# A change to a kernel

A Trainium2 kernel in Tile for eight cores. Each change is traced through the code before it is run; then its result is given, and at the end why.

## The inputs

From the reference program:

~~~python
kernel_name = 'mk_macaron_d1_jaxref_r8_037da5'
~~~

The reference program's inputs, by name, type and shape, before any split over the cores:

~~~text
L0_attn_hidden_states: bfloat16 [16, 256, 128]
L0_attn_W_qkv: bfloat16 [128, 512]
L0_attn_W_g: bfloat16 [128, 256]
L0_attn_W_proj: bfloat16 [256, 128]
L0_attn_decay: bfloat16 [8]
L0_ffn_Wq: bfloat16 [128, 128]
L0_ffn_bq: bfloat16 [128]
L0_ffn_Wk: bfloat16 [128, 128]
L0_ffn_bk: bfloat16 [128]
L0_ffn_Wv: bfloat16 [128, 128]
L0_ffn_bv: bfloat16 [128]
L0_ffn_Wo: bfloat16 [128, 128]
L0_ffn_bo: bfloat16 [128]
L0_ffn_router_w: bfloat16 [128, 1]
L0_ffn_router_b: bfloat16 [1]
L0_ffn_W1: bfloat16 [4, 128, 512]
L0_ffn_b1: bfloat16 [4, 512]
L0_ffn_W2: bfloat16 [4, 512, 128]
L0_ffn_b2: bfloat16 [4, 128]
L0_ffn_ln1_g: bfloat16 [128]
L0_ffn_ln1_b: bfloat16 [128]
L0_ffn_ln2_g: bfloat16 [128]
L0_ffn_ln2_b: bfloat16 [128]
~~~

## The kernel

This version passes the check below.

~~~python
import numpy as np
import ml_dtypes
from concourse import mybir
from concourse.libnrt import PhysicalAddress, get_dma_mask_from_physical, logical_to_physical_core_id
BF = mybir.dt.bfloat16
F32 = mybir.dt.float32
I32 = mybir.dt.int32
ALU = mybir.AluOpType
ACT = mybir.ActivationFunctionType
POOL = mybir.EngineType.Pool
SHARD = ("core_a", "core_b", "hbm")
EPS = 1e-5
NB = 2
def input_shard_spec():
    return {"L0_attn_hidden_states": (SHARD, None, None)}
def _bf16_consts():
    eye = np.eye(128)
    cst = np.eye(128)
    cst[:, 127] = 0.0
    cst[127, :127] = -1.0
    cst[127, 127] = 0.0
    row0 = np.zeros((128, 128))
    row0[0, :] = 1.0
    blk = np.kron(np.eye(4), np.full((32, 32), 1.0 / 32))
    kmask = np.zeros((128, 4, 256))
    rmask = np.zeros((128, 2, 256))
    for d in range(128):
        kmask[d, (d // 8) % 4, :] = 1.0
        rmask[d, (d // 16) % 2, :] = 1.0
    e127 = np.zeros((128, 128))
    e127[0, 127] = 1.0
    parts = [eye, cst, row0, blk, np.zeros((128, 128)), e127, kmask.reshape(128, -1), rmask.reshape(128, -1)]
    return np.concatenate(parts, axis=1).astype(ml_dtypes.bfloat16)
def _f32_consts():
    half = 64
    base_scale = (np.arange(0, 128, 2, dtype=np.float64) + 0.4 * 128) / (1.4 * 128)
    pos = np.arange(256, dtype=np.float64)
    scale = base_scale[None, :] ** (pos[:, None] / 512.0)
    inv_freq = 1.0 / 10000.0 ** (np.arange(half, dtype=np.float64) / half)
    ang = pos[:, None] * inv_freq[None, :]
    sin, cos = np.sin(ang), np.cos(ang)
    rep = lambda a: np.repeat(a, 2, axis=1).T
    cq, sq = rep(cos * scale) * 0.25, rep(sin * scale) * 0.25
    ck, sk = rep(cos / scale), rep(sin / scale)
    s = np.arange(128)[:, None]
    t = np.concatenate([np.arange(256), np.arange(128)])[None, :]
    diff = t - s
    expo = np.maximum(diff, 0).astype(np.float64)
    causal = (diff >= 0).astype(np.float64)
    rot = np.concatenate([cq, ck, sq, sk], axis=1)
    return rot.astype(np.float32), np.concatenate([expo, causal], axis=1).astype(np.float32)
def kernel(tc, ins, outs):
    nc = tc.nc
    out = outs[0]
    g = lambda n: ins["L0_" + n]
    pe, ve, sc, po = nc.tensor, nc.vector, nc.scalar, nc.gpsimd
    rot_np, dec_np = _f32_consts()
    cb_d = nc.inline_tensor(_bf16_consts(), name="cb_const")
    rot_d = nc.inline_tensor(rot_np, name="rot_const")
    dec_d = nc.inline_tensor(dec_np, name="dec_const")
    with (
        tc.sbuf_pool(name="cst", bufs=1) as cp,
        tc.sbuf_pool(name="wrk", bufs=2) as wp,
        tc.psum_pool(name="psb", bufs=2) as pb,
        tc.psum_pool(name="pss", bufs=4) as pss,
    ):
        nm = [0]
        def ct(shape, dt, name):
            return cp.tile(shape, dt, name=name)
        def wt(shape, dt, name, bufs=None):
            return wp.tile(shape, dt, name=name, tag=name, bufs=bufs)
        def sm(shape=(128, 512), dt=F32):
            nm[0] += 1
            return pss.tile(list(shape), dt, name=f"sm{nm[0]}", tag="sm")
        def big(shape=(128, 1024)):
            nm[0] += 1
            return pb.tile(list(shape), F32, name=f"bg{nm[0]}", tag="big")
        sc.preload_act_table_set("natural_log_exp_and_others")
        xin = ct([128, NB, 2, 128], BF, "xin")
        cb = ct([128, 6 * 128 + 1536], BF, "cb")
        wq = ct([128, 128], BF, "wq"); wk = ct([128, 128], BF, "wk"); wv = ct([128, 128], BF, "wv"); wo = ct([128, 128], BF, "wo")
        w1 = ct([128, 4, 512], BF, "w1"); w2 = ct([128, 4, 4, 128], BF, "w2")
        wqkv = ct([128, 512], BF, "wqkv"); wg = ct([128, 256], BF, "wg"); wpj = ct([128, 2, 128], BF, "wpj")
        rot = ct([128, 1024], F32, "rot"); dec = ct([128, 768], F32, "dec")
        vec = ct([16, 128], BF, "vec")
        b1r = ct([1, 2048], BF, "b1r"); b2r = ct([1, 512], BF, "b2r")
        xsrc = g("attn_hidden_states").rearrange("b (p j) d -> p b (j d)", p=128)
        for b in range(NB):
            nc.sync.dma_start(out=xin[:, b].rearrange("p j d -> p (j d)"), in_=xsrc[:, b])
        nc.sync.dma_start(out=cb[:], in_=cb_d[:, :])
        nc.sync.dma_start(out=wq[:], in_=g("ffn_Wq")[:, :])
        nc.sync.dma_start(out=wk[:], in_=g("ffn_Wk")[:, :])
        nc.sync.dma_start(out=wv[:], in_=g("ffn_Wv")[:, :])
        po.memset(vec[:], 0.0)
        vrows = ["ffn_bq", "ffn_bv", "ffn_bo", "ffn_ln1_g", "ffn_ln1_b", "ffn_ln2_g", "ffn_ln2_b"]
        for i, nmv in enumerate(vrows):
            po.dma_start(out=vec[i:i + 1, :], in_=g(nmv).rearrange("(o d) -> o d", o=1))
        po.dma_start(out=vec[7:8, :], in_=g("ffn_router_w").rearrange("d o -> o d"))
        po.dma_start(out=vec[8:9, 0:1], in_=g("ffn_router_b").rearrange("(o d) -> o d", o=1))
        po.dma_start(out=vec[9:10, 0:8], in_=g("attn_decay").rearrange("(o d) -> o d", o=1))
        nc.sync.dma_start(out=wo[:], in_=g("ffn_Wo")[:, :])
        nc.sync.dma_start(out=b1r[:], in_=g("ffn_b1").rearrange("(o e) f -> o (e f)", o=1))
        nc.sync.dma_start(out=b2r[:], in_=g("ffn_b2").rearrange("(o e) f -> o (e f)", o=1))
        nc.sync.dma_start(out=w1[:], in_=g("ffn_W1").rearrange("e d f -> d e f"))
        nc.sync.dma_start(out=w2[:], in_=g("ffn_W2").rearrange("e (c p) d -> p e c d", p=128))
        nc.sync.dma_start(out=wqkv[:], in_=g("attn_W_qkv")[:, :])
        nc.sync.dma_start(out=wg[:], in_=g("attn_W_g")[:, :])
        nc.sync.dma_start(out=wpj[:], in_=g("attn_W_proj").rearrange("(c p) d -> p c d", p=128))
        nc.sync.dma_start(out=dec[:], in_=dec_d[:, :])
        nc.sync.dma_start(out=rot[:], in_=rot_d[:, :])
        idn, cst, row0, blk, zer, e127 = (cb[:, 128 * i:128 * i + 128] for i in range(6))
        kmask = cb[:, 768:768 + 1024].rearrange("p (j t) -> p j t", j=4)
        rmask = cb[:, 768 + 1024:768 + 1536].rearrange("p (j t) -> p j t", j=2)
        every = ct([128, 8, 512], BF, "every")
        po.memset(every[:].bitcast(I32), 0)
        epsc = ct([128, 1], F32, "epsc"); ve.memset(epsc[:], EPS)
        onec = ct([128, 1], F32, "onec"); ve.memset(onec[:], 1.0)
        eidx = ct([128, 2, 4], F32, "eidx")
        for e in range(4):
            ve.memset(eidx[:, :, e], float(e))
        vsb = [ct([128, 2, 16, 9], BF, f"vsb{b}") for b in range(NB)]
        n1b = [ct([128, 2, 128], BF, f"n1b{b}") for b in range(NB)]
        for b in range(NB):
            po.memset(vsb[b][:], 1.0)
            po.memset(n1b[b][:], 1.0)
        colp = sm([128, 16], BF)
        pe.transpose(colp[:], vec[:], idn[0:16, 0:16])
        col = ct([128, 16], F32, "col")
        ve.tensor_copy(col[:], colp[:])
        bq_c, bv_c, g1_c, be1_c = col[:, 0:1], col[:, 1:2], col[:, 3:4], col[:, 4:5]
        colb = ct([128, 16], BF, "colb")
        ve.tensor_copy(colb[:], colp[:])
        sel = ct([16, 16, 128], BF, "sel")
        po.tensor_copy(sel[:], idn[0:16, 0:16].unsqueeze(2).to_broadcast([16, 16, 128]))
        bcp = sm([128, 4, 128])
        for k, i in enumerate((3, 7, 5, 6)):
            pe.matmul(bcp[:, k], lhsT=sel[:, i], rhs=vec[:], start=True, stop=True)
        bc = ct([128, 4, 128], F32, "bc")
        ve.tensor_copy(bc[:], bcp[:])
        wkey = ct([128, 128], F32, "wkey"); po.tensor_tensor(out=wkey[:], in0=bc[:, 0], in1=bc[:, 1], op=ALU.mult)
        g2h = ct([128, 128], F32, "g2h"); po.tensor_scalar(out=g2h[:], in0=bc[:, 2], scalar1=0.5, scalar2=1.0, op0=ALU.mult, op1=ALU.mult)
        be2h = ct([128, 128], F32, "be2h"); po.tensor_scalar(out=be2h[:], in0=bc[:, 3], scalar1=0.5, scalar2=1.0, op0=ALU.mult, op1=ALU.mult)
        c0p = sm([128, 16])
        pe.matmul(c0p[:, 0:1], lhsT=colb[:, 4:5].to_broadcast([128, 128]), rhs=colb[:, 7:8], start=True, stop=True)
        pe.matmul(c0p[:, 1:2], lhsT=sel[:, 8], rhs=vec[:, 0:1], start=True, stop=True)
        pe.matmul(c0p[:, 8:16], lhsT=sel[:, 9], rhs=vec[:, 0:8], start=True, stop=True)
        c0s = ct([128, 16], F32, "c0s")
        ve.tensor_copy(c0s[:, 0:2], c0p[:, 0:2])
        c0 = ct([128, 1], F32, "c0"); ve.tensor_tensor(out=c0[:], in0=c0s[:, 0:1], in1=c0s[:, 1:2], op=ALU.add)
        lnd = ct([128, 8], F32, "lnd")
        ve.tensor_scalar(out=lnd[:], in0=c0p[:, 8:16], scalar1=1e-18, scalar2=None, op0=ALU.max)
        sc.activation(lnd[:], lnd[:], ACT.Ln)
        bop = sm([1, 128])
        pe.matmul(bop[:], lhsT=colb[:, 1:2], rhs=wo[:], start=True, stop=False)
        pe.matmul(bop[:], lhsT=idn[0:16, 2:3], rhs=vec[:], start=False, stop=True)
        bo2 = ct([128, 2, 128], BF, "bo2")
        po.memset(bo2[:], 0.0)
        ve.tensor_copy(bo2[0:1], bop[:].unsqueeze(1).to_broadcast([1, 2, 128]))
        t1 = ct([128, 128], BF, "t1")
        ve.tensor_scalar(out=t1[:, 0:127], in0=cst[:, 0:127], scalar1=g1_c, scalar2=None, op0=ALU.mult)
        ve.tensor_copy(t1[:, 127:128], be1_c)
        w1f = ct([128, 4, 512], BF, "w1f")
        cef = ct([128, 4, 128], BF, "cef")
        for e in range(4):
            wps = sm()
            pe.matmul(wps[:], lhsT=t1[:], rhs=w1[:, e], start=True, stop=False)
            pe.matmul(wps[:], lhsT=e127[0:1, :], rhs=b1r[:, e * 512:(e + 1) * 512], start=False, stop=True)
            sc.activation(w1f[:, e], wps[:], ACT.Copy)
        cps = sm()
        pe.matmul(cps[:], lhsT=t1[:], rhs=idn.unsqueeze(1).to_broadcast([128, 4, 128]), start=True, stop=False)
        pe.matmul(cps[:], lhsT=e127[0:1, :], rhs=b2r[:], start=False, stop=True)
        ve.tensor_copy(cef[:], cps[:].rearrange("p (e d) -> p e d", e=4))
        wr = ct([128, 256], BF, "wr")
        wqk = wqkv[:, 0:256].rearrange("p (i two) -> p i two", two=2)
        wrv = wr[:].rearrange("p (i two) -> p i two", two=2)
        po.tensor_scalar(out=wrv[:, :, 0], in0=wqk[:, :, 1], scalar1=-1.0, scalar2=1.0, op0=ALU.mult, op1=ALU.mult)
        po.tensor_copy(wrv[:, :, 1], wqk[:, :, 0])
        vm = ct([128, 8], F32, "vm")
        ve.tensor_reduce(out=vm[:], in_=wqkv[:, 256:512].rearrange("p (h v) -> p h v", h=8), axis=mybir.AxisListType.X, op=ALU.add)
        ve.tensor_scalar(out=vm[:], in0=vm[:], scalar1=-1.0 / 32, scalar2=None, op0=ALU.mult)
        wvc = ct([128, 256], BF, "wvc")
        po.tensor_tensor(out=wvc[:].rearrange("p (h v) -> p h v", h=8), in0=wqkv[:, 256:512].rearrange("p (h v) -> p h v", h=8),
                         in1=vm[:].unsqueeze(2).to_broadcast([128, 8, 32]), op=ALU.add)
        dm = ct([128, 8, 384], BF, "dm")
        def build_decay():
            for h in range(8):
                dtmp = wt([128, 384], F32, "dtmp")
                sc.activation(dtmp[:], dec[:, 0:384], ACT.Exp, scale=lnd[:, h:h + 1])
                po.tensor_tensor(out=dm[:, h], in0=dtmp[:], in1=dec[:, 384:768], op=ALU.mult)
        def stats(src, name):
            mv = wt([128, 2, 2], F32, "mv", 4)
            rs = wt([128, 2], F32, "rs", 4)
            st = wt([128, 2, 6], F32, "st", 4)
            for j in range(2):
                ve.bn_stats(st[:, j], src[:, j])
                ve.bn_aggr(mv[:, j], st[:, j])
            ln = wt([128, 2], F32, "lnv", 4)
            sc.activation(ln[:], mv[:, :, 1], ACT.Ln, bias=epsc[:])
            sc.activation(rs[:], ln[:], ACT.Exp, scale=-0.5)
            return mv, rs
        def norm_t(src, natural):
            mv, rs = stats(src, "a")
            hn = wt([128, 2, 128], BF, "hn")
            for j in range(2):
                ve.tensor_scalar(out=hn[:, j], in0=src[:, j], scalar1=mv[:, j, 0:1], scalar2=rs[:, j:j + 1], op0=ALU.subtract, op1=ALU.mult)
            tp = sm([128, 2, 128], BF)
            for j in range(2):
                pe.transpose(tp[:, j], hn[:, j], idn)
            hT = wt([128, 256], BF, "hT")
            if natural:
                ve.tensor_copy(hT[:].rearrange("d (p j) -> d j p", j=2), tp[:])
            else:
                ve.tensor_copy(hT[:], tp[:].rearrange("d j p -> d (j p)"))
            return hT, rs
        def ffn_attn(b, x):
            hT, rs0 = norm_t(x, False)
            qk = sm()
            pe.matmul(qk[:, 0:256], lhsT=wq[:], rhs=hT[:], start=True, stop=True)
            pe.matmul(qk[:, 256:512], lhsT=wk[:], rhs=hT[:], start=True, stop=True)
            qT = wt([128, 256], BF, "qT"); kT = wt([128, 256], BF, "kT"); kM = wt([128, 4, 256], BF, "kM")
            ve.tensor_scalar(out=qT[:], in0=qk[:, 0:256], scalar1=bq_c, scalar2=None, op0=ALU.add)
            sc.activation(kT[:], qk[:, 256:512], ACT.Copy)
            ve.tensor_tensor(out=kM[:], in0=kT[:].unsqueeze(1).to_broadcast([128, 4, 256]), in1=kmask, op=ALU.mult)
            vp = sm([128, 2, 128])
            for kt in range(2):
                pe.matmul(vp[:, kt], lhsT=hT[:, kt * 128:(kt + 1) * 128], rhs=wv[:], start=True, stop=True)
            sc.activation(vsb[b][:, :, :, 0:8], vp[:].rearrange("p k (h d) -> p k h d", h=16), ACT.Copy)
            pv = sm([128, 2, 16, 9])
            pe.matmul(pv[:].rearrange("p a h d -> p (a h d)"), lhsT=zer, rhs=cb[:, 512:512 + 288], start=True, stop=True)
            for j in range(4):
                for rp in range(2):
                    s = big([128, 2, 2, 256])
                    for kt in range(2):
                        for rr in range(2):
                            r = rp * 2 + rr
                            pe.matmul(s[:, rr, kt], lhsT=kM[32 * r:32 * r + 32, j, kt * 128:(kt + 1) * 128], rhs=qT[32 * r:32 * r + 32, :], start=True, stop=True)
                    pT = wt([128, 2, 2, 256], BF, "pT", 3)
                    sc.activation(pT[:], s[:], ACT.Exp, scale=8.0 ** -0.5)
                    for rr in range(2):
                        h = 4 * (rp * 2 + rr) + j
                        for qt in range(2):
                            for kt in range(2):
                                pe.matmul(pv[:, qt, h, :], lhsT=pT[:, rr, kt, qt * 128:(qt + 1) * 128], rhs=vsb[b][:, kt, h, :],
                                          start=False, stop=True, skip_group_check=True)
            rc = wt([128, 2, 16], F32, "rc")
            ve.reciprocal(rc[:], pv[:, :, :, 8])
            at = wt([128, 2, 128], BF, "at")
            ve.tensor_tensor(out=at[:].rearrange("p a (h d) -> p a h d", h=16), in0=pv[:, :, :, 0:8],
                             in1=rc[:].unsqueeze(3).to_broadcast([128, 2, 16, 8]), op=ALU.mult)
            tp = sm([128, 2, 128], BF)
            for j in range(2):
                pe.transpose(tp[:, j], at[:, j], idn)
            aT = wt([128, 256], BF, "aT")
            ve.tensor_copy(aT[:], tp[:].rearrange("d j p -> d (j p)"))
            op = sm([128, 2, 128])
            pe.matmul(op[:].rearrange("p a d -> p (a d)"), lhsT=row0, rhs=bo2[:].rearrange("p a d -> p (a d)"), start=True, stop=True)
            r1 = wt([128, 2, 128], F32, "r1")
            for j in range(2):
                pe.matmul(op[:, j], lhsT=aT[:, j * 128:(j + 1) * 128], rhs=wo[:], start=False, stop=True, skip_group_check=True)
            for j in range(2):
                ve.scalar_tensor_tensor(out=r1[:, j], in0=x[:, j], scalar=rs0[:, j:j + 1], in1=op[:, j], op0=ALU.mult, op1=ALU.add)
            return r1
        def ffn_moe(b, x, r1, o, relu_act):
            xb = wt([128, 2, 128], F32, "xb")
            po.tensor_tensor(out=xb[:], in0=x[:], in1=be2h[:].unsqueeze(1).to_broadcast([128, 2, 128]), op=ALU.add)
            mv, rs = stats(r1, "b")
            ka = wt([128, 2], F32, "ka")
            for j in range(2):
                scr = wt([128, 128], F32, "scr")
                ve.scalar_tensor_tensor(out=scr[:], in0=r1[:, j], scalar=mv[:, j, 0:1], in1=wkey[:], op0=ALU.subtract, op1=ALU.mult, accum_out=ka[:, j:j + 1])
                ve.tensor_scalar(out=n1b[b][:, j, 0:127], in0=r1[:, j, 0:127], scalar1=mv[:, j, 0:1], scalar2=rs[:, j:j + 1], op0=ALU.subtract, op1=ALU.mult)
            key = wt([128, 2], F32, "key"); ki = wt([128, 2], I32, "ki"); adj = wt([128, 2], F32, "adj"); oh = wt([128, 2, 4], F32, "oh")
            ve.tensor_tensor(out=key[:], in0=ka[:], in1=rs[:], op=ALU.mult)
            ve.tensor_scalar(out=ki[:], in0=key[:], scalar1=c0[:], scalar2=None, op0=ALU.add)
            ve.scalar_tensor_tensor(out=adj[:], in0=key[:], scalar=c0[:], in1=ki[:], op0=ALU.add, op1=ALU.is_lt)
            ve.tensor_tensor(out=ki[:], in0=ki[:], in1=adj[:], op=ALU.subtract)
            ve.tensor_scalar(out=ki[:], in0=ki[:], scalar1=3, scalar2=None, op0=ALU.bitwise_and)
            ve.tensor_tensor(out=oh[:], in0=ki[:].unsqueeze(2).to_broadcast([128, 2, 4]), in1=eidx[:], op=ALU.is_equal)
            xe = wt([128, 4, 2, 128], BF, "xe")
            for j in range(2):
                for e in range(4):
                    ve.tensor_scalar(out=xe[:, e, j], in0=n1b[b][:, j], scalar1=oh[:, j, e:e + 1], scalar2=None, op0=ALU.mult)
            xp = sm([128, 4, 2, 128], BF)
            for e in range(4):
                for j in range(2):
                    pe.transpose(xp[:, e, j], xe[:, e, j], idn)
            xT = wt([128, 4, 256], BF, "xT")
            ve.tensor_copy(xT[:], xp[:].rearrange("d e j p -> d e (j p)"))
            y = sm([128, 2, 128])
            pe.matmul(y[:].rearrange("p a d -> p (a d)"), lhsT=zer, rhs=cb[:, 512:768], start=True, stop=True)
            for e in range(4):
                z = big([128, 4, 256])
                for c in range(4):
                    pe.matmul(z[:, c], lhsT=w1f[:, e, c * 128:(c + 1) * 128], rhs=xT[:, e], start=True, stop=True)
                h = wt([128, 4, 256], BF, "h", 3)
                if relu_act[e]:
                    sc.activation(h[:], z[:], ACT.Relu)
                else:
                    ve.tensor_scalar(out=h[:], in0=z[:], scalar1=0.0, scalar2=None, op0=ALU.max)
                for j in range(2):
                    pe.matmul(y[:, j], lhsT=xT[:, e, j * 128:(j + 1) * 128], rhs=cef[:, e], start=False, stop=True, skip_group_check=True)
                    for c in range(4):
                        pe.matmul(y[:, j], lhsT=h[:, c, j * 128:(j + 1) * 128], rhs=w2[:, e, c], start=False, stop=True, skip_group_check=True)
            mv2, rs2 = stats(y, "c")
            for j in range(2):
                u = wt([128, 128], F32, "u")
                ve.scalar_tensor_tensor(out=u[:], in0=y[:, j], scalar=mv2[:, j, 0:1], in1=g2h[:], op0=ALU.subtract, op1=ALU.mult)
                ve.scalar_tensor_tensor(out=o[:, j], in0=u[:], scalar=rs2[:, j:j + 1], in1=xb[:, j], op0=ALU.mult, op1=ALU.add)
        def retention(b, x, o):
            hT, _ = norm_t(x, True)
            a1 = sm(); a2 = sm()
            for i in range(2):
                pe.matmul(a1[:, i * 256:(i + 1) * 256], lhsT=wqkv[:, i * 128:(i + 1) * 128], rhs=hT[:], start=True, stop=True)
                pe.matmul(a2[:, i * 256:(i + 1) * 256], lhsT=wr[:, i * 128:(i + 1) * 128], rhs=hT[:], start=True, stop=True)
            m1 = wt([128, 512], BF, "m1"); m2 = wt([128, 512], BF, "m2"); qkr = wt([128, 512], BF, "qkr")
            ve.tensor_tensor(out=m1[:], in0=a1[:], in1=rot[:, 0:512], op=ALU.mult)
            ve.tensor_tensor(out=m2[:], in0=a2[:], in1=rot[:, 512:1024], op=ALU.mult)
            ve.tensor_tensor(out=qkr[:], in0=m1[:], in1=m2[:], op=ALU.add)
            kM = wt([128, 2, 256], BF, "kR")
            ve.tensor_tensor(out=kM[:], in0=qkr[:, 256:512].unsqueeze(1).to_broadcast([128, 2, 256]), in1=rmask, op=ALU.mult)
            vp = sm([128, 2, 256])
            for kt in range(2):
                pe.matmul(vp[:, kt], lhsT=hT[:, kt * 128:(kt + 1) * 128], rhs=wvc[:], start=True, stop=True)
            vr = wt([128, 2, 256], BF, "vr")
            sc.activation(vr[:], vp[:], ACT.Copy)
            gp = sm([128, 2, 256])
            for c in range(2):
                pe.matmul(gp[:, c], lhsT=wg[:, c * 128:(c + 1) * 128], rhs=hT[:], start=True, stop=True)
            eg = wt([128, 2, 256], F32, "eg"); l1 = wt([128, 2, 256], F32, "l1")
            gs = wt([128, 2, 256], BF, "gs")
            sc.activation(eg[:], gp[:], ACT.Exp, scale=-1.0)
            sc.activation(gs[:], gp[:], ACT.Copy)
            ve.tensor_scalar(out=eg[:], in0=eg[:], scalar1=1e18, scalar2=1.0, op0=ALU.min, op1=ALU.add)
            sc.activation(l1[:], eg[:], ACT.Ln)
            pr = wt([128, 8, 384], BF, "pr")
            for rp in range(2):
                for par in range(2):
                    s = big([128, 2, 512])
                    for rr in range(2):
                        r = 2 * rp + rr
                        q = qkr[32 * r:32 * r + 32, 0:256]
                        pe.matmul(s[:, rr, 0:256], lhsT=kM[32 * r:32 * r + 32, par, 0:128], rhs=q, start=True, stop=True)
                        pe.matmul(s[:, rr, 256:384], lhsT=kM[32 * r:32 * r + 32, par, 128:256], rhs=q[:, 128:256], start=True, stop=True)
                    h0 = 4 * rp + par
                    ve.tensor_tensor(out=pr[:, h0:h0 + 3:2], in0=s[:, :, 0:384], in1=dm[:, h0:h0 + 3:2], op=ALU.mult)
            ot = sm([128, 2, 256])
            pe.matmul(ot[:].rearrange("p a d -> p (a d)"), lhsT=zer, rhs=cb[:, 0:512], start=True, stop=True)
            for c in range(2):
                for hh in range(4):
                    h = 4 * c + hh
                    pe.matmul(ot[32 * hh:32 * hh + 32, c, :], lhsT=vr[:, 0, 32 * h:32 * h + 32], rhs=pr[:, h, 0:256], start=False, stop=True, skip_group_check=True)
                    pe.matmul(ot[32 * hh:32 * hh + 32, c, 128:256], lhsT=vr[:, 1, 32 * h:32 * h + 32], rhs=pr[:, h, 256:384], start=False, stop=True, skip_group_check=True)
            sq = wt([128, 2, 256], BF, "sq")
            sc.activation(sq[:], ot[:], ACT.Square)
            og = wt([128, 2, 256], BF, "og")
            ve.tensor_tensor(out=og[:], in0=ot[:], in1=gs[:], op=ALU.mult)
            vps = sm([128, 2, 256])
            pe.matmul(vps[:].rearrange("p a d -> p (a d)"), lhsT=blk, rhs=sq[:].rearrange("p a d -> p (a d)"), start=True, stop=True)
            lv = wt([128, 2, 256], F32, "lv")
            sc.activation(lv[:], vps[:], ACT.Ln, bias=epsc[:])
            ve.scalar_tensor_tensor(out=lv[:], in0=lv[:], scalar=0.5, in1=l1[:], op0=ALU.mult, op1=ALU.add)
            f = wt([128, 2, 256], BF, "f")
            sc.activation(f[:], lv[:], ACT.Exp, scale=-1.0)
            ve.tensor_tensor(out=og[:], in0=og[:], in1=f[:], op=ALU.mult)
            pj = sm([128, 2, 128])
            ogv = og[:].rearrange("v c (p j) -> v c j p", j=2)
            for j in range(2):
                for c in range(2):
                    pe.matmul(pj[:, j], lhsT=ogv[:, c, j], rhs=wpj[:, c], start=(c == 0), stop=(c == 1))
            ve.tensor_tensor(out=o[:], in0=pj[:], in1=x[:], op=ALU.add)
        x1 = [ct([128, 2, 128], F32, f"x1{b}") for b in range(NB)]
        x2 = [ct([128, 2, 128], F32, f"x2{b}") for b in range(NB)]
        xo = [ct([128, 2, 128], BF, f"xo{b}") for b in range(NB)]
        def chain(b):
            ra = ffn_attn(b, xin[:, b]); yield
            ffn_moe(b, xin[:, b], ra, x1[b], [0, 1, 0, 1]); yield
            retention(b, x1[b], x2[b]); yield
            ra = ffn_attn(b, x2[b]); yield
            ffn_moe(b, x2[b], ra, xo[b], [0, 1, 0, 1]); yield
        ch = [chain(b) for b in range(NB)]
        for i, b in enumerate([0,0,0,0,0,1,1,1,1,1]):
            next(ch[b])
            if i == 0:
                build_decay()
        of = out.rearrange("(r b) (p j) d -> p r b (j d)", p=128, r=8)
        with tc.collective(replica_groups=[list(range(8))], shared_outs=[every[:]], sems=1) as cc:
            (recv,) = cc.sems
            for arm in tc.SwitchCoreId([POOL], n=128):
                lg = arm.logical
                r = lg % 8
                me = arm.pa.phys
                if r == 0:
                    cc.wait_entry_barrier(synchronizes=[])
                    tot = 0
                    for k in range(1, 8):
                        s = logical_to_physical_core_id(lg + k, arm.node_id_4, trn_type="TRN2")
                        tot += NB * bin(get_dma_mask_from_physical(s, me)).count("1")
                    cc.wait_inc(recv, tot, acquire=[every[:]])
                    continue
                dst = logical_to_physical_core_id(lg - r, arm.node_id_4, trn_type="TRN2")
                pa = PhysicalAddress.from_phys(dst)
                for b in range(NB):
                    cc.remote_dma(every[:, r, b * 256:(b + 1) * 256], xo[b][:].rearrange("p j d -> p (j d)"), remote_sem=recv,
                                  pid=pa.pnc, routing_id=pa.rid, dma_engine_mask=get_dma_mask_from_physical(me, dst))
        ev = every[:].rearrange("p r (b d) -> p r b d", b=2)
        for b in range(NB):
            nc.sync.dma_start(out=of[:, 0, b], in_=xo[b][:].rearrange("p j d -> p (j d)"))
        nc.sync.dma_start(out=of[:, 1:4], in_=ev[:, 1:4])
        nc.scalar.dma_start(out=of[:, 4:8], in_=ev[:, 4:8])
~~~

## The check

Each version is built for the chip and then run in the instruction-level simulator with its race detector on. The run must end, and the outputs must be finite and agree with the reference within bounds. A version can fail by a data race, a semaphore race, a deadlock, NaN or inf, wrong values, a read of memory that it has not written, or a refusal by the build. The simulator fills memory that was never written with NaN and refuses most reads of bytes that still belong to an earlier tile. Tile gives a tile its slot at its first write; tiles of one tag take their slots in the order in which the code first writes them, while other ready work may be reordered; a deadlock over slots is found when the kernel is built.

## Change 1, to the kernel above

~~~diff
--- before.py
+++ after.py
@@ -65,10 +65,11 @@
         tc.psum_pool(name="pss", bufs=4) as pss,
     ):
         nm = [0]
+        cur = ['']
         def ct(shape, dt, name):
             return cp.tile(shape, dt, name=name)
         def wt(shape, dt, name, bufs=None):
-            return wp.tile(shape, dt, name=name, tag=name, bufs=bufs)
+            return wp.tile(shape, dt, name=name + cur[0], tag=name + cur[0], bufs=bufs)
         def sm(shape=(128, 512), dt=F32):
             nm[0] += 1
             return pss.tile(list(shape), dt, name=f"sm{nm[0]}", tag="sm")
@@ -379,6 +380,7 @@
             ffn_moe(b, x2[b], ra, xo[b], [0, 1, 0, 1]); yield
         ch = [chain(b) for b in range(NB)]
         for i, b in enumerate([0,0,0,0,0,1,1,1,1,1]):
+            cur[0] = 'AB'[b]
             next(ch[b])
             if i == 0:
                 build_decay()
~~~

### Trace

1. The diff, hunk by hunk. Hunk 1 adds `cur = ['']` and makes `wt` use `name + cur[0]` both as tile name and as tag, in pool `wrk` (`bufs=2` by default, 3 or 4 for a few tags). Hunk 2 sets `cur[0] = 'AB'[b]` before each `next(ch[b])`. No PSUM tag, semaphore, shape or engine operand is touched.

2. Which suffix does each `wt` call see? The loop list is `[0,0,0,0,0,1,1,1,1,1]`. Trip 0 sets 'A' and runs `ffn_attn(0, ...)`, then `build_decay()` runs with 'A' still set, so its tag is `dtmpA` only. Trip 4 is chain 0's last stage, under 'A'. Trip 5 sets 'B' and runs the first stage of chain 1; trip 9 is its last. Each generator body runs only inside `next`, so no call sees the empty string, and nothing requests a `wt` tag before trip 0.

3. Could a name be written under one tag and read under another? Readers hold the tile object (`ra`, `hT`, `rs0`, `r1`), not a name. `ra` is made and used within one chain. Nothing is read that its own call did not write, and appending A or B makes no two old names equal.

4. Does slot rotation become unsafe? Within a chain, `r1A` is made at trips 0 and 3, in two slots. `stats` makes `mv` at most three times in an attention plus FFN pair, with 4 slots. Chain 1 no longer waits on chain 0's releases, so fewer slot waits exist than before. PSUM tags `sm` and `big` are still requested in the same code order. No new slot cycle is seen.

5. Space: every tag of the chains now exists twice, so `wrk` nearly doubles. This growth is large, so it is summed per partition, with small tiles padded to 32 bytes.

6. Pool `cst`, `bufs=1`. Inputs: xin 1024, cb 4608, wq/wk/wv/wo 1024, w1 4096, w2 4096, wqkv 1024, wg 512, wpj 512, rot 4096, dec 3072, vec 256, b1r 4096, b2r 1024: 29440. Then every 8192, epsc/onec/eidx 96, vsb 1152, n1b 1024, col and colb 96, sel 4096, bc 2048, wkey/g2h/be2h 1536, c0s/c0/lnd 128: 18368, running 47808. Then bo2 512, t1 256, w1f 4096, cef 1024, wr 512, vm 32, wvc 512, dm 6144, x1 2048, x2 2048, xo 1024: 18208. Total 66016.

7. Pool `wrk`, one chain, bufs counted. Stats: mv 128, rs 128, st 256, lnv 128 = 640. Attention: hn 1024, hT 1024, qT 1024, kT 1024, kM 4096, pT 6144, rc 256, at 1024, aT 1024, r1 2048 = 18688. FFN: xb 2048, ka 64, scr 1024, key/ki/adj/oh 256, xe 4096, xT 4096, h 6144, u 1024 = 18752. Retention: m1/m2/qkr 6144, kR 2048, vr 2048, eg and l1 8192, gs 2048, pr 12288, sq 2048, og 2048, lv 4096, f 2048 = 43008. Sum 81088.

8. Before: 66016 + 81088 + dtmp 3072 = 150176, which fits. After: 66016 + 2 × 81088 + 3072 = 231264 bytes. The Trainium skill's SBUF page gives 224 KiB per partition (229376 bytes) and about 208 KiB usable (212992) once the DMA descriptor scratch is taken. The new total exceeds the usable figure by 18272 bytes and even the raw one by 1888.

9. Is any of that total avoidable? `cst` and `wrk` are open together in one `with`, so neither reuses the other's bytes. The retention tags are used only once per chain now: `prA` gets one tile, yet its tag carries `bufs=2`. If unused second slots took no space, 43008 bytes would drop out and 188256 would fit. A tag's slots are `bufs` times its largest tile, though, so the second slot is reserved whether or not it is filled. The printed lines lower no `bufs` to compensate.

10. Weighing: ordering, tags and reads all close. The fault is space, met at build time before anything is simulated. The remaining doubt is whether single-use tags reserve both slots. Forecast: the build should refuse the kernel because the two pools no longer fit in SBUF.

Verdict before the run: the build refuses it (chance of passing: 12 in 100).

### Result

The version was refused by the build.

~~~text
ValueError: Not enough space for pool "wrk" with 161.375 kb per partition, max_allocated=0 in MemoryType.SB. There was 143.375 kb per partition left
Pool allocated at kernel.py:73
~~~

## Trying a fix

Steps 8 to 10 found this fault: pool "wrk" asks 161.375 kb, the 2 × 81088 + 3072 = 165248 bytes of step 8, against 143.375 kb left. A repair must free 18432 bytes; unused second slots of `pr`, `eg` and `l1` hold 20480 over both chains.

~~~diff
--- before.py
+++ after.py
@@ -328,5 +328,5 @@
             for c in range(2):
                 pe.matmul(gp[:, c], lhsT=wg[:, c * 128:(c + 1) * 128], rhs=hT[:], start=True, stop=True)
-            eg = wt([128, 2, 256], F32, "eg"); l1 = wt([128, 2, 256], F32, "l1")
+            eg = wt([128, 2, 256], F32, "eg", 1); l1 = wt([128, 2, 256], F32, "l1", 1)
             gs = wt([128, 2, 256], BF, "gs")
             sc.activation(eg[:], gp[:], ACT.Exp, scale=-1.0)
@@ -334,5 +334,5 @@
             ve.tensor_scalar(out=eg[:], in0=eg[:], scalar1=1e18, scalar2=1.0, op0=ALU.min, op1=ALU.add)
             sc.activation(l1[:], eg[:], ACT.Ln)
-            pr = wt([128, 8, 384], BF, "pr")
+            pr = wt([128, 8, 384], BF, "pr", 1)
             for rp in range(2):
                 for par in range(2):
~~~

Per chain one slot goes from `pr` (6144 bytes), `eg` and `l1` (2048 each), so `wrk` falls to 144768 bytes, 2048 below the 146816 left. `retention` runs once per chain and makes each of these tiles once, so no tile waits for the dropped slot. PSUM tags keep their order. The refusal hid any later fault from the altered schedule, but the split tags only remove slot waits, so that risk looks small. Chance of passing: 93 in 100.

The patched version passed the check.

The pass confirms that the total now fits and that no second fault was hidden. The patch cures the fault for the check, and was not run on a chip. It gives up no overlap: `retention` makes one `pr`, one `eg` and one `l1` per chain, so the dropped slots were never filled. Other tags made once there, such as `kR` or `vr`, could be trimmed too. No run tested either hunk alone.

## Why change 1 failed

The deciding rule is that a tag reserves `bufs` times its largest tile, filled or not, and a pool must fit beside the other open pools. The code gives the slot counts and the build's message bears the rule out. Before the change both chains drew on the same unsuffixed tags, so `wrk` came to 84160 bytes, which fits beside `cst`.

On a chip. The build refuses this version, so no program exists and nothing reaches a chip.

The trace in hindsight. The forecast was right, by the true cause; steps 7 to 9 decided it. The `wrk` part of step 8's sum agrees with the message to the byte.

Step 8's 18272 bytes is correct against its rounded figure of 212992, but the true excess is 18432. The bytes left by the message and step 6's `cst` sum of 66016 make 212832, which is 160 less than 212992; the printed lines do not explain the 160.

Step 3 is false in "Nothing is read that its own call did not write": `ffn_moe` reads the `r1` tile that the earlier `ffn_attn` call wrote. That read is safe because the tile object is passed on as `ra`, so the slip does not touch the verdict. Step 4's "Chain 1 no longer waits on chain 0's releases" holds only for the `wrk` tags: both chains still share the PSUM tags `sm` and `big`, so chain 1 can still wait there.

Step 10's open doubt is settled: second slots are reserved even for single-use tags such as `prA`, since the reported size includes them. The patched version passed with three such slots per chain removed. The trace named no second fault, and the run showed none.

To carry over. When a change splits pool tags by a suffix, sum every tag's `bufs` times its largest tile for each suffix it is requested under, single-use tags included, and compare the pool with the space the other open pools leave.
